# A change to a kernel

A Trainium2 kernel in Tile. Each change is traced through the code before it is run; then its result is given, and at the end why.

## The inputs

From the reference program:

~~~python
kernel_name = 'mk_adaln_d2_jaxref_r8_c41b63'
~~~

The reference program's inputs, by name, type and shape:

~~~text
L0_attn_x: float32 [8, 512, 128]
L0_attn_Wq: float32 [128, 128]
L0_attn_bq: float32 [128]
L0_attn_Aq: float32 [8, 128]
L0_attn_Bq: float32 [128, 8]
L0_attn_Wk: float32 [128, 128]
L0_attn_bk: float32 [128]
L0_attn_Ak: float32 [8, 128]
L0_attn_Bk: float32 [128, 8]
L0_attn_Wv: float32 [128, 128]
L0_attn_bv: float32 [128]
L0_attn_Av: float32 [8, 128]
L0_attn_Bv: float32 [128, 8]
L0_attn_Wo: float32 [128, 128]
L0_attn_bo: float32 [128]
L0_attn_Ao: float32 [8, 128]
L0_attn_Bo: float32 [128, 8]
L0_ffn_w_router: float32 [8, 128]
L0_ffn_W1: float32 [8, 512, 128]
L0_ffn_b1: float32 [8, 512]
L0_ffn_W2: float32 [8, 128, 512]
L0_ffn_b2: float32 [8, 128]
L0_ffn_Ws1: float32 [512, 128]
L0_ffn_bs1: float32 [512]
L0_ffn_Ws2: float32 [128, 512]
L0_ffn_bs2: float32 [128]
L0_c: float32 [8, 128]
L0_wmod: float32 [128, 768]
L1_attn_conv_w: float32 [128, 1, 4]
L1_attn_conv_b: float32 [128]
L1_attn_Win: float32 [128, 80]
L1_attn_b_in: float32 [80]
L1_attn_Wout: float32 [16, 128]
L1_attn_b_out: float32 [128]
L1_attn_A_log: float32 [16]
L1_ffn_dw_kernel: float32 [128, 1, 3]
L1_ffn_dw_bias: float32 [128]
L1_ffn_pw_w: float32 [128, 128]
L1_ffn_pw_b: float32 [128]
L1_ffn_router_w: float32 [8, 128]
L1_ffn_router_b: float32 [8]
L1_ffn_expert_w: float32 [8, 128, 128]
L1_ffn_expert_b: float32 [8, 128]
L1_ffn_out_w: float32 [128, 128]
L1_ffn_out_b: float32 [128]
L1_ffn_norm_w: float32 [128]
L1_ffn_ff_down_w: float32 [32, 128]
L1_ffn_ff_down_b: float32 [32]
L1_ffn_ff_up_w: float32 [128, 32]
L1_ffn_ff_up_b: float32 [128]
L1_c: float32 [8, 128]
L1_wmod: float32 [128, 768]
~~~

## The kernel

This version passes the check below. Parts that the changes do not touch are left out, as marked.

~~~python
import math
from contextlib import ExitStack
import concourse.bass as bass
import concourse.tile as tile
from concourse import mybir
from concourse.masks import make_identity
from concourse._compat import with_exitstack
from concourse.bass import IndirectOffsetOnAxis
FP = mybir.dt.float32
I32 = mybir.dt.int32
U32 = mybir.dt.uint32
AF = mybir.ActivationFunctionType
ALU = mybir.AluOpType
AX = mybir.AxisListType
PSUM = bass.MemoryType.PSUM
B, S, D = 8, 512, 128
P = 128
NC4 = S // P
NT = B * NC4
NE, NF = 8, 4
# ... lines 21 to 25 left out
BLK = 256
PB = (6, 2)
PC = tuple(n * NC4 for n in PB)
CAP = tuple(n * S for n in PB)
NBLK = tuple(2 * n * S // BLK + NE - 1 for n in PB)
def home(b):
    return (0, b) if b < PB[0] else (1, b - PB[0])
# ... lines 33 to 44 left out
        self.engine, self.pin = engine, pin
# ... lines 46 to 69 left out
):
    nc = tc.nc
    V, A, G, T, Q = nc.vector, nc.scalar, nc.gpsimd, nc.tensor, nc.sync
    const = ctx.enter_context(tc.tile_pool(name="const", bufs=1))
    stat = ctx.enter_context(tc.tile_pool(name="stat", bufs=4))
# ... lines 75 to 77 left out
        return const.tile(shape, FP, tag=name, name=name)
# ... lines 79 to 81 left out
    for b in range(B):
        xb = ct([P, NC4, D], f"x{b}")
        nc.sync.dma_start(out=xb, in_=x_in[b].rearrange("(c p) d -> p c d", p=P))
        xs.append(xb)
    ident = ct([P, P], "ident")
# ... lines 87 to 117 left out
    def col(name, i=0, n=1):
        a = COLS[name][0] + i
        return pc[:, a : a + n]
# ... lines 121 to 124 left out
    tri = ct([P, NE, NE], "tri")
# ... lines 126 to 128 left out
    ones = ct([P, P], "ones")
    V.memset(ones, 1.0)
    before = ct([P, P], "before")
# ... lines 132 to 158 left out
    ga_rows = ct([P, B, D], "ga_rows")
# ... lines 160 to 162 left out
    with tc.tile_pool(name="ps0", bufs=3, space=PSUM) as ps0:
# ... lines 164 to 217 left out
    def modulate(dst, pt, mod, ks, kc, b):
        A.activation(
# ... lines 220 to 222 left out
            bias=mod[:, ks, b : b + 1],
            scale=mod[:, kc, b : b + 1],
# ... lines 225 to 240 left out
    def ranks(p, pool, on):
        shape = [P, NC4, NE, NE]
        pj = p.unsqueeze(2).to_broadcast(shape)
        pe = p.unsqueeze(3).to_broadcast(shape)
        gt = pool.tile(shape, FP, tag="rk_gt", name="rk_gt", bufs=1)
        eq = pool.tile(shape, FP, tag="rk_eq", name="rk_eq", bufs=1)
        V.tensor_tensor(gt, pj, pe, ALU.is_gt)
        V.tensor_tensor(eq, pj, pe, ALU.is_equal)
        G.tensor_tensor(eq, eq, tri.unsqueeze(1).to_broadcast(shape), ALU.mult)
        on.tensor_tensor(gt, gt, eq, ALU.add)
        rk = pool.tile([P, NC4, NE], FP, tag="rk", name="rk")
        if on is V:
            V.tensor_reduce(rk, gt, AX.X, ALU.add)
        else:
            folded(rk, gt)
        return rk
    def bc8(t):
        return t.unsqueeze(2).to_broadcast([P, NC4, NE])
    def root_begin(r, var, eps, scale=None, on=None):
# ... lines 260 to 273 left out
    dram = ctx.enter_context(tc.tile_pool(name="rows", bufs=1, space=bass.MemoryType.DRAM))
    x_rows = [dram.tile([NE * CAP[h], D], FP, tag=f"x_rows{h}", name=f"x_rows{h}") for h in range(2)]
    y_rows = [dram.tile([NBLK[h] * BLK, D], FP, tag=f"y_rows{h}", name=f"y_rows{h}") for h in range(2)]
    g_rows = [dram.tile([NE, S], FP, tag=f"g_rows{b}", name=f"g_rows{b}") for b in range(B)]
# ... lines 278 to 287 left out
    pin = tc.keep_in_program_order
    V, A, G, Q = (InOrder(e, pin) for e in (V, A, G, Q))
# ... lines 290 to 292 left out
    with tc.tile_pool(name="at", bufs=2) as at, tc.tile_pool(name="sc", bufs=4, space=PSUM) as psc, tc.tile_pool(
        name="mx", bufs=2, space=PSUM
    ) as pmx:
# ... lines 296 to 303 left out
        def pair(name):
            return pmx.tile([P, 2, S], FP, tag="mx", name=name)
        def bank(name):
            return psc.tile([P, NC4, P], FP, tag="sc", name=name)
        def flat(ps):
            return ps.rearrange("p c t -> p (c t)")
# ... lines 310 to 340 left out
        def values(b):
            ht = batch[b]["ht"]
            ps = bank("pv")
# ... lines 344 to 385 left out
        def scores(t, half):
# ... lines 387 to 389 left out
            for i in range(2):
                j = 2 * half + i
                r = 32 * j
                ps = flat(bank("ps"))
                pin(
                    T.matmul(
                        ps, lhsT=kt[r : r + 32, kc * P : (kc + 1) * P], rhs=qt[r : r + 32, :], start=True, stop=True
# ... lines 397 to 405 left out
        def weigh(g, qc):
            b, m = g // 4, g % 4
            q = slice(P * qc, P * qc + P)
            ps = bank("av")
# ... lines 410 to 436 left out
        def channels_back(b):
# ... lines 438 to 443 left out
            wo = at.tile([P, D], FP, tag="wo", name="wo")
# ... lines 445 to 456 left out
        after = {}
# ... lines 458 to 496 left out
        def tokens(b, step):
# ... lines 498 to 504 left out
            elif step <= NC4:
# ... lines 506 to 508 left out
                A.activation(
# ... lines 510 to 512 left out
                    bias=chosen["nm"][:, c : c + 1],
                    scale=rs2[:, b * NC4 + c : b * NC4 + c + 1],
# ... lines 515 to 528 left out
        def route(b):
            h, j = home(b)
            hh, i4 = half[h], slice(NC4 * j, NC4 * j + NC4)
# ... lines 532 to 539 left out
        def choose(b, step):
            h, j = home(b)
            hh, i4 = half[h], slice(NC4 * j, NC4 * j + NC4)
# ... lines 543 to 549 left out
            elif step == 2:
                sm = stat.tile([P, NC4], FP, tag="sm4", name="sm4")
                V.tensor_reduce(sm, pr, AX.X, ALU.add)
                V.reciprocal(sm, sm)
                G.tensor_tensor(pr, pr, bc8(sm), ALU.mult)
            elif step == 3:
                chosen["rk"] = ranks(pr, fr, G)
            else:
                rk = chosen.pop("rk")
                sel = chosen[b] = fr.tile([P, NC4, NE], FP, tag="sel", name="sel")
                V.tensor_scalar(sel, rk, 2.0, None, ALU.is_lt)
                which = hh["which"][:, :, i4, :]
                for k in range(2):
                    V.tensor_scalar(which[:, k, :, :], rk, float(k), None, ALU.is_equal)
                G.tensor_tensor(hh["gate"][:, i4, 0:NE], sel, pr, ALU.mult)
                tmp = fr.tile([P, 2, NC4, NE], FP, tag="tmp", name="tmp")
                G.tensor_tensor(tmp, which, pr.unsqueeze(1).to_broadcast([P, 2, NC4, NE]), ALU.mult)
                folded(hh["gates"][:, :, i4], tmp)
        def place(b, step):
            h, j = home(b)
            hh, i4 = half[h], slice(NC4 * j, NC4 * j + NC4)
            if step == 0:
                sel = chosen[b]
                ps = bank("pcount")
                counts = [ps[:, k, 0 : NC4 * NE] for k in range(2)]
                for m, dst in zip((before, ones), counts):
                    pin(T.matmul(dst, lhsT=m, rhs=sel.rearrange("p c e -> p (c e)"), start=True, stop=True))
                cnt = fr.tile([P, 2, NC4 * NE], FP, tag="cnt", name="cnt")
                A.copy(cnt, ps[:, 0:2, 0 : NC4 * NE])
                chosen["cnt"] = cnt
            elif step == 1:
                cnt = chosen.pop("cnt")
                ahead, tot = (cnt[:, k, :].rearrange("p (c e) -> p e c", e=NE) for k in range(2))
                nxt = hh["next"]
# ... lines 584 to 587 left out
            else:
                inc = chosen.pop("inc")
                tmp = fr.tile([P, 2, NC4, NE], FP, tag="tmp", name="tmp")
                at_e = inc.rearrange("p e c -> p c e").unsqueeze(1).to_broadcast([P, 2, NC4, NE])
                G.tensor_tensor(tmp, hh["which"][:, :, i4, :], at_e, ALU.mult)
                folded(hh["xrows"][:, :, i4], tmp)
                ux = chosen["ux", b] = fr.tile([P, 2, NC4], U32, tag="ux", name="ux")
                G.tensor_copy(ux, hh["xrows"][:, :, i4])
        def scatter(b, n):
            h, _ = home(b)
# ... lines 598 to 608 left out
        def table(h, step):
            hh, n, j = half[h], NBLK[h], CAP[h] // BLK
            shape = [P, n, NE]
            def tt(m, name):
                return fr.tile([P, NBLK[0] * NE], FP, tag=name, name=name, bufs=1)[:, 0:m]
            if step == 0:
                own = stat.tile([P, NE], FP, tag="own", name="own")
                V.scalar_tensor_tensor(own, count[:, 0:NE], -float(CAP[h]), hh["next"], ALU.mult, ALU.add)
                cmp = tt(NE * j, "cmp").rearrange("p (e j) -> p e j", j=j)
                steps = stat.tile([P, CAP[0] // BLK], FP, tag="steps", name="steps")[:, 0:j]
                V.tensor_scalar(steps, count[:, 0:j], float(BLK), None, ALU.mult)
                V.tensor_tensor(
                    cmp,
                    own.unsqueeze(2).to_broadcast([P, NE, j]),
                    steps.unsqueeze(1).to_broadcast([P, NE, j]),
                    ALU.is_gt,
                )
                ends = stat.tile([P, NE], FP, tag="ends", name="ends")
                V.tensor_reduce(ends, cmp, AX.X, ALU.add)
                cmp = tt(NE * NE, "cmp").rearrange("p (e j) -> p e j", j=NE)
                V.tensor_tensor(cmp, ends.unsqueeze(1).to_broadcast([P, NE, NE]), tri, ALU.mult)
                ahead = stat.tile([P, NE], FP, tag="ahead", name="ahead")
                V.tensor_reduce(ahead, cmp, AX.X, ALU.add)
                V.tensor_tensor(ends, ends, ahead, ALU.add)
                V.tensor_scalar(ahead, ahead, float(BLK), None, ALU.mult)
                V.scalar_tensor_tensor(hh["shift"], count[:, 0:NE], -float(CAP[h]), ahead, ALU.mult, ALU.add)
                blocks["ends"] = ends
            elif step == 1:
                cmb = blocks["cmb"] = tt(n * NE, "cmb").rearrange("p (n e) -> p n e", e=NE)
                V.tensor_tensor(
                    cmb,
                    count[:, 0:n].unsqueeze(2).to_broadcast(shape),
                    blocks.pop("ends").unsqueeze(1).to_broadcast(shape),
# ... lines 642 to 644 left out
                V.tensor_reduce(of, cmb, AX.X, ALU.add)
                V.tensor_scalar(of, of, float(NE - 1), None, ALU.min)
                V.tensor_copy(hh["of"], of)
                V.tensor_tensor(
                    cmb, of.unsqueeze(2).to_broadcast(shape), count[:, 0:NE].unsqueeze(1).to_broadcast(shape), ALU.is_equal
                )
            elif step == 2:
                wide = tt(n * NE, "wide").rearrange("p (n e) -> p n e", e=NE)
                V.tensor_tensor(wide, blocks["cmb"], hh["shift"].unsqueeze(1).to_broadcast(shape), ALU.mult)
                row0 = tt(n, "of")
                V.tensor_reduce(row0, wide, AX.X, ALU.add)
                V.scalar_tensor_tensor(row0, count[:, 0:n], float(BLK), row0, ALU.mult, ALU.subtract)
                V.tensor_scalar(row0, row0, float(NE * CAP[h] - BLK), None, ALU.min)
                V.tensor_copy(hh["row0"], row0)
            else:
                f = step - 3
                wide = tt(n * NE, "wide").rearrange("p (n e) -> p n e", e=NE)
                b1 = col("b1", 0, NE * NF).rearrange("p (e f) -> p f e", f=NF)
                G.tensor_tensor(wide, blocks["cmb"], b1[:, f : f + 1, :].to_broadcast(shape), ALU.mult)
                folded(hh["bias"][:, :, f], wide)
        def rows_back(h):
            hh = half[h]
            shape = [P, 2, PC[h], NE]
            tmp = fr.tile([P, 2 * PC[0] * NE], FP, tag="tmph", name="tmph", bufs=1)[:, 0 : 2 * PC[h] * NE]
            tmp = tmp.rearrange("p (k c e) -> p k c e", k=2, e=NE)
            V.tensor_tensor(
                tmp, hh["which"], hh["shift"].unsqueeze(1).unsqueeze(1).to_broadcast(shape), ALU.mult
            )
            yr = stat.tile([P, 2, PC[0]], FP, tag="yr", name="yr", bufs=1)[:, :, 0 : PC[h]]
            V.tensor_reduce(yr, tmp, AX.X, ALU.add)
            V.tensor_tensor(hh["yrows"], yr, hh["xrows"], ALU.add)
        def fill(h, i, n):
            wide = x_rows[h].rearrange("(p r) d -> p (r d)", p=P).rearrange("p (k s) -> p k s", s=P)
            Q.dma_start(out=wide[:, i : i + n, :], in_=zeros.unsqueeze(1).to_broadcast([P, n, P]))
        fills = [(h, i) for h in range(2) for i in range(0, NE * CAP[h] * D // P // P, 16)]
        for k, (h, i) in enumerate(fills):
            at_slot(2 * k, lambda h=h, i=i: fill(h, i, 16))
        steps = [(tokens, i) for i in range(NC4 + 2)] + [(turn,), (route,)]
        steps += [(choose, i) for i in range(5)] + [(place, i) for i in range(3)] + [(scatter, i) for i in range(2 * NC4)]
        when_slot = (51, 54, 55, 56, 57, 58, 62, 64, 66, 68, 70, 72, 76, 78, 80, 82)
        when_slot += tuple(84 + 2 * i for i in range(2 * NC4))
        for b in range(B - 1):
            for (do, *args), s in zip(steps, when_slot):
                at_slot(32 * b + s, lambda do=do, b=b, args=args: do(b, *args))
        for i in range(TABLE):
            at_slot(32 * PB[0] + 52 + (4 * i if i < 3 else 2 * i + 6), lambda i=i: table(0, i))
        def slot(s):
# ... lines 692 to 698 left out
            for do in after.get(s, []):
                do()
# ... lines 701 to 703 left out
        def when(t, do, *args):
            events.setdefault(t, []).append(lambda: do(*args))
        def lt(shape, name, tag=None, bufs=1):
            return lw.tile(shape, FP, tag=tag or name, name=name, bufs=bufs)
        def b4(b):
            return slice(NC4 * b, NC4 * b + NC4)
        shared, turned = {}, {}
        def routed(h, i):
            def fetch(it):
                e, r = (
                    nc.values_load(
# ... lines 715 to 718 left out
                        skip_runtime_bounds_check_because="held to the last one by a minimum",
                    )
                    for name, most in (("of", NE - 1), ("row0", NE * CAP[h] - BLK))
# ... lines 722 to 724 left out
                Q.dma_start(out=it["xg"], in_=x_rows[h][bass.ds(r, BLK), :].rearrange("(c p) d -> p c d", p=P))
                it["w1"] = fr.tile([P, NF * P], FP, tag="w1b", name="w1b", bufs=3)
                Q.dma_start(out=it["w1"], in_=w1t[:, bass.ds(e, 1), :].rearrange("p o f -> p (o f)"))
            def fetch_2(it):
                it["w2"] = fr.tile([P, NF, D], FP, tag="w2b", name="w2b", bufs=3)
                Q.dma_start(
# ... lines 731 to 733 left out
            def turn_in(it):
                ps = bank("pxt")
                for c in range(2):
                    pin(T.transpose(ps[:, c, :], it["xg"][:, c, :], ident))
                it["x"] = fw.tile([P, BLK], FP, tag="xt", name="xt")
                V.tensor_copy(it["x"], flat(ps)[:, 0:BLK])
            def leave(it, py):
                yb = fw.tile([P, 2, D], FP, tag="yb", name="yb", bufs=3)
                A.copy(yb, py[:, 0:2, :])
                Q.dma_start(
                    out=y_rows[h][BLK * i : BLK * (i + 1), :].rearrange("(c p) d -> p c d", p=P), in_=yb
                )
            return {
# ... lines 747 to 751 left out
                "bias": lambda f: half[h]["bias"][:, i, f : f + 1],
            }
        def everyone(b, i):
            h, j = home(b)
            hh = half[h]
            def fetch(it):
                if i == 0:
                    turned[b] = fw.tile([P, S], FP, tag="hl", name="hl", bufs=3)
                    Q.dma_start(out=turned[b], in_=h_chan[b])
                it["w1"], it["w2"] = ws1, ws2
                it["x"] = turned[b][:, BLK * i : BLK * (i + 1)]
            def turn_in(it):
                pg = bank("pgt")
                c0 = NC4 * j + 2 * i
                for c in range(2):
                    pin(T.transpose(pg[0 : NE + 1, c, :], hh["gate"][:, c0 + c, :], ident))
                it["gt"] = fw.tile([NE + 1, BLK], FP, tag="gt", name="gt", bufs=3)
                V.tensor_copy(it["gt"], flat(pg)[0 : NE + 1, 0:BLK])
            def first(it, py):
                for c in range(2):
                    pin(
                        T.matmul(
                            py[:, c, :],
                            lhsT=it["gt"][:, c * P : (c + 1) * P],
                            rhs=b2_sb,
                            start=(c == 0),
                            stop=False,
                            skip_group_check=True,
                        )
                    )
            def leave(it, py):
                if i == 0:
                    shared[b] = lt([P, NC4, D], "sh", bufs=B)
                A.copy(shared[b][:, 2 * i : 2 * i + 2, :], py[:, 0:2, :])
            it = {
                "fetch": fetch,
                "fetch_2": lambda it: None,
                "turn_in": turn_in,
                "leave": leave,
                "bias": lambda f: col("bs1", f),
                "shared": True,
            }
            it["first"] = lambda py: first(it, py)
            return it
        def up(it):
            ph = pair("ph").rearrange("p a (b t) -> p (a b) t", t=BLK)
            for f in range(NF):
                pin(T.matmul(ph[:, f, :], lhsT=it["w1"][:, f * P : (f + 1) * P], rhs=it["x"], start=True, stop=True))
            it["hid"] = fw.tile([P, NF, BLK], FP, tag="hid", name="hid")
            for f in range(NF):
                A.activation(it["hid"][:, f, :], ph[:, f, :], AF.Gelu_apprx_tanh, bias=it["bias"](f))
        def down(it):
            py = bank("pyb")
# ... lines 805 to 819 left out
        def gather(b, n):
            c, k = n // 2, n % 2
            h, j = home(b)
            if n == 0:
                gathered[b] = lt([P, 2, NC4, D], "yg", bufs=3)
# ... lines 825 to 832 left out
        def combine(b):
            h, j = home(b)
            acc, yg = shared[b], gathered.pop(b)
# ... lines 836 to 841 left out
            V.tensor_tensor(acc, acc, sb_rows[:, b : b + 1, :].to_broadcast([P, NC4, D]), ALU.mult)
            V.tensor_tensor(xs[b], xs[b], acc, ALU.add)
            stats(xs[b], mv3, b)
        k1 = {}
        def row_tiles(src, dst):
            for b0 in range(0, B, 4):
                pg = bank("prow")
                for b in range(b0, b0 + 4):
                    pin(
                        T.matmul(
                            pg[:, b - b0, :], lhsT=src[:, b : b + 1].to_broadcast([P, P]), rhs=ident, start=True, stop=True
                        )
                    )
                A.copy(dst[b0 // 4], pg)
        def fours(rows):
            return [rows[:, b0 : b0 + 4, :] for b0 in range(0, B, 4)]
        def scaled_rows(k, c, dst):
            g = stat.tile([P, B], FP, tag="mag", name="gcol")
            V.tensor_scalar(g, mod1[:, k, :], col(c), None, ALU.mult)
            row_tiles(g, fours(dst))
        def norm_row():
            pg = bank("pnw")
            pin(T.matmul(pg[:, 0, :], lhsT=col("norm_w").to_broadcast([P, P]), rhs=ident, start=True, stop=True))
            k1["nw"] = lt([P, D], "nw")
            A.copy(k1["nw"], pg[:, 0, :])
        def states_1():
            rep = lt([16, 8, 16], "rep")
            V.tensor_copy(rep, ident[0:16, 0:16].unsqueeze(1).to_broadcast([16, 8, 16]))
            pr = flat(bank("prep"))
            pin(
                T.matmul(
                    pr[:, 0 : 6 + D], lhsT=rep.rearrange("n b m -> n (b m)"), rhs=ssm_sb, start=True, stop=True
                )
            )
            sr = k1["sr"] = lt([P, 6 + D], "sr")
            V.tensor_copy(sr, pr[:, 0 : 6 + D])
            hm = lt([P, 2], "hm")
            V.tensor_reduce(hm, ident.rearrange("p (s h n) -> p h s n", h=2, n=16), AX.XY, ALU.add)
# ... lines 880 to 889 stand in the diff
                c = slice(16 * h, 16 * h + 16)
                V.tensor_copy(wip[:, 0, h, c], win_sb[:, 0:16])
                for k in (1, 2):
                    two = win_sb[:, 32 * k - 16 : 32 * k + 16].rearrange("p (n two) -> p n two", two=2)
# ... lines 894 to 900 stand in the diff
            small = k1["small"] = lt([P, 1], "small")
            V.tensor_scalar(small, an, -A_EPS, None, ALU.is_gt)
            large = lt([P, 1], "large")
            V.tensor_scalar(large, small, -1.0, 1.0, ALU.mult, ALU.add)
            asm = k1["asm"] = lt([P, 1], "asm")
            V.tensor_mul(asm, an, small)
            inva = k1["inva"] = lt([P, 1], "inva")
# ... lines 908 to 925 stand in the diff
                V.tensor_scalar(pwk[:, t, :], l1w_sb[:, 0, :], col("dw_k", t), None, ALU.mult)
            pp = flat(bank("ppb"))
            pin(T.matmul(pp[:, 0:1], lhsT=l1w_sb[:, 0, :], rhs=col("dw_bias"), start=True, stop=True))
            pwb = k1["pwb"] = lt([P, 1], "pwb")
            V.tensor_add(pwb, pp[:, 0:1], col("pw_b"))
        held = {}
        def centre(b, mv, rs, v):
            r = rs[:, b4(b)]
            root_end(r, v)
            nm = stat.tile([P, NC4], FP, tag="nm", name="nm")
            V.scalar_tensor_tensor(nm, mv[:, b4(b), 0], -1.0, r, ALU.mult, ALU.mult)
            xh = lt([P, NC4, D], "xh", bufs=2)
            for c in range(NC4):
                A.activation(
                    xh[:, c, :], xs[b][:, c, :], AF.Identity, bias=nm[:, c : c + 1], scale=r[:, c : c + 1]
                )
            return xh
        def channels(b, xh, ks, kc, lead, tail):
            hq = lt([P, S + 2], "hq", bufs=3)
            if lead:
                G.memset(hq[:, 0:lead], 0.0)
            if tail:
                G.memset(hq[:, lead + S : lead + S + tail], 0.0)
            pt = bank("ptn")
            for c in range(NC4):
# ... lines 951 to 957 stand in the diff
            held["xh", b] = centre(b, mv3, rs3, held.pop(("v3", b)))
            G.tensor_tensor(xs[b], xs[b], gab_rows[:, b : b + 1, :].to_broadcast([P, NC4, D]), ALU.add)
        def ssm_channels(b):
            held["hp", b] = channels(b, held.pop(("xh", b)), 0, 1, 1, 1)
        def ssm_conv(b):
            hp, n = held.pop(("hp", b)), S - 1
            xc = lt([P, S], "xc", bufs=2)
            G.memset(xc[:, n:S], 0.0)
            V.tensor_scalar(xc[:, 0:n], hp[:, 0:n], col("conv_w", 0), col("conv_b"), ALU.mult, ALU.add)
            for k in range(1, 4):
                V.scalar_tensor_tensor(
                    xc[:, 0:n], hp[:, k : k + n], col("conv_w", k), xc[:, 0:n], ALU.mult, ALU.add
                )
            held["xc", b] = xc
# ... lines 972 to 1049 stand in the diff
                    T.matmul(
                        py[:, c, :], lhsT=held["ci"][r, c * P : (c + 1) * P], rhs=wo[r, :], start=True, stop=True
# ... lines 1052 to 1057 stand in the diff
            held["v4", b] = root_begin(rs4[:, b4(b)], mv4[:, b4(b), 1], 1e-5)
        def ffn_centre(b):
            held["xh", b] = centre(b, mv4, rs4, held.pop(("v4", b)))
            G.tensor_tensor(xs[b], xs[b], cb_rows[:, b : b + 1, :].to_broadcast([P, NC4, D]), ALU.add)
        def ffn_channels(b):
            held["hq", b] = channels(b, held.pop(("xh", b)), 3, 4, 2, 0)
        def ffn_pointwise(b):
            hq = held.pop(("hq", b))
            pw = flat(bank("pw"))
            for t in range(3):
                pin(T.matmul(pw, lhsT=k1["pwk"][:, t, :], rhs=hq[:, t : t + S], start=(t == 0), stop=(t == 2)))
            x1 = flat(lt([P, NC4, D], "x1", tag="sh", bufs=B))
            sl = lt([P, S], "sl", tag="xc", bufs=2)
            A.activation(sl, pw, AF.Silu, bias=k1["pwb"])
            G.tensor_tensor(x1, hq[:, 2 : S + 2], sl, ALU.add)
            x1s[b] = x1
        def ffn_logits(b):
            x1 = x1s[b]
            pl = bank("pl1")
            for c in range(NC4):
                pin(
                    T.matmul(
                        pl[:, c, 0:NE], lhsT=x1[:, c * P : (c + 1) * P], rhs=wrout_sb[:, 1, :], start=True, stop=True
                    )
                )
# ... lines 1083 to 1098 stand in the diff
        def ffn_gates_out(b):
            pg = flat(bank("pgt1"))
            for c in range(NC4):
                pin(T.transpose(pg[0:NE, c * P : (c + 1) * P], ffn[b]["gate"][:, c, :], ident))
# ... lines 1103 to 1121 stand in the diff
                pin(
                    T.matmul(
                        ffn[b]["r"][:, c, :],
                        lhsT=x[:, c * P : (c + 1) * P],
                        rhs=w,
                        start=(start and c == 0),
                        stop=stop,
                        skip_group_check=True,
                    )
                )
        def expert_in(b, e):
            pe = flat(bank("pe"))
            pin(T.matmul(pe, lhsT=l1w_sb[:, 2 + e, :], rhs=x1s[b], start=True, stop=True))
            ye = ek.tile([P, S], FP, tag="ye", name="ye", bufs=5)
            A.activation(ye, pe, AF.Silu, bias=col("eb", e))
# ... lines 1137 to 1151 stand in the diff
            f["ss"] = stat.tile([P, NC4], FP, tag="ss4", name="ss4")
            sq = ek.tile([P, D], FP, tag="sq", name="sq", bufs=1)
            for c in range(NC4):
                A.activation(sq, f["r"][:, c, :], AF.Square, accum_out=f["ss"][:, c : c + 1])
        def rms_root(b):
            f = ffn[b]
            f["rr"] = stat.tile([P, NC4], FP, tag="rr4", name="rr4")
            f["v"] = root_begin(f["rr"], f["ss"], 1e-6, 1.0 / D)
        def rms_scale(b):
            f = ffn[b]
            root_end(f["rr"], f["v"])
            h2 = f["h2"] = ek.tile([P, NC4, D], FP, tag="h2", name="h2", bufs=1)
            for c in range(NC4):
                V.scalar_tensor_tensor(h2[:, c, :], f["r"][:, c, :], f["rr"][:, c : c + 1], k1["nw"], ALU.mult, ALU.mult)
        def rms_turn(b):
            f = ffn[b]
            pt = bank("ph2")
            for c in range(NC4):
                pin(T.transpose(pt[:, c, :], f["h2"][:, c, :], ident))
            f["h2t"] = flat(lt([P, NC4, D], "h2t", tag="sh", bufs=B))
            A.copy(f["h2t"], flat(pt))
            f["diag"] = ek.tile([P, D], FP, tag="diag", name="diag", bufs=4)
            V.tensor_scalar(f["diag"], ident, mod1[:, 5, b : b + 1], None, ALU.mult)
            f["up"] = ek.tile([32, D], FP, tag="futg", name="futg", bufs=4)
            V.tensor_tensor(f["up"], fut_sb, mpads[b // 4][0:32, b % 4, :], ALU.mult)
        def ff_down(b):
            f = ffn[b]
            pf = flat(bank("pf"))
            pin(T.matmul(pf[0:32, :], lhsT=fdt_sb, rhs=f["h2t"], start=True, stop=True))
            f["ff"] = ek.tile([32, S], FP, tag="ff", name="ff", bufs=4)
            A.activation(f["ff"], pf[0:32, :], AF.Gelu, bias=fdb_sb)
        def ff_up(b):
            f = ffn[b]
            pu = bank("pu")
            for c in range(NC4):
                q = slice(c * P, (c + 1) * P)
                pin(
                    T.matmul(
                        pu[:, c, :], lhsT=f["h2t"][:, q], rhs=f["diag"], start=(c == 0), stop=False, skip_group_check=True
                    )
                )
            for c in range(NC4):
                q = slice(c * P, (c + 1) * P)
                pin(
                    T.matmul(
                        pu[:, c, :], lhsT=f["ff"][:, q], rhs=f["up"], start=False, stop=True, skip_group_check=True
                    )
                )
# ... lines 1200 to 1207 stand in the diff
            when(t, do, last, *args)
        for i in range(TABLE):
            when(22 + i, table, 1, i)
        when(21, rows_back, 0)
        when(29, rows_back, 1)
        when(6, row_tiles, mod1[:, 2, :], fours(ga_rows))
        when(7, scaled_rows, 2, "b_out", gab_rows)
        when(13, row_tiles, mod0[:, 5, :], fours(sb_rows))
        when(14, scaled_rows, 5, "ff_up_b", cb_rows)
        when(10, row_tiles, mod1[:, 5, :], mpads[0:2])
        when(11, norm_row)
        when(23, states_1)
        when(26, states_2)
        when(28, pointwise)
# ... lines 1222 to 1273 stand in the diff
        LAST = 2 * STEPS + 8
        at_slot(LAST - 3, lambda: work[0]["fetch"](work[0]))
        at_slot(LAST - 2, lambda: (work[0]["fetch_2"](work[0]), work[1]["fetch"](work[1])))
        at_slot(LAST - 1, lambda: (work[1]["fetch_2"](work[1]), work[2]["fetch"](work[2])))
        for s in range(min(after), LAST):
            slot(s)
        ate_cm.__exit__(None, None, None)
        lw_cm = tc.tile_pool(name="lw", bufs=1, reuse_waits="tile")
        lw = lw_cm.__enter__()
        fw_cm = tc.tile_pool(name="fw", bufs=2, reuse_waits="tile")
        fw = fw_cm.__enter__()
        slots = iter(range(LAST, max(after) + 1))
        for i in range(-1, n + 1):
# ... lines 1287 to 1293 left out
            if 0 <= i + 1 < n:
                work[i + 1]["turn_in"](work[i + 1])
            if 0 <= i < n:
                up(work[i])
            if 0 <= i < n - 3:
                work[i + 3]["fetch"](work[i + 3])
            if i >= 1:
                down(work[i - 1])
            if 0 <= i < n - 2:
                work[i + 2]["fetch_2"](work[i + 2])
            if i < n:
                for do in events.pop(i, []):
                    do()
# ... lines 1307 to 1310 left out
        er_cm = tc.tile_pool(name="er", bufs=1, side="right", reuse_waits="tile")
        er = er_cm.__enter__()
        for t in sorted(events):
            for do in events[t]:
                do()
# ... lines 1316 to 1318 left out
def kernel(**inputs):
# ... lines 1320 to 1331 left out
    columns = {
        "bq": q("bq"), "bk": q("bk"), "bv": q("bv"), "bo": q("bo"), "bs2": f("bs2"), "conv_b": s("conv_b"),
# ... lines 1334 to 1336 left out
        "conv_w": s("conv_w").reshape(D, 4), "dw_k": g("dw_kernel").reshape(D, 3),
    }
    b_in = s("b_in")
    arrays = {
# ... lines 1341 to 1343 left out
        "lora": np.stack([q("A" + n) for n in "qkvo"] + [q("B" + n).T for n in "qkvo"], axis=1),
# ... lines 1345 to 1361 left out
    feeds, args = {}, []
    for name, v in arrays.items():
        v = np.ascontiguousarray(v)
        feeds[f"in_{name}"] = v
        args.append(nc.dram_tensor(f"in_{name}", v.shape, mybir.dt.from_np(v.dtype), kind="ExternalInput").ap())
    args.append(nc.dram_tensor("out_0", (B, S, D), FP, kind="ExternalOutput").ap())
    with tile.TileContext(nc) as tc:
        tile_adaln_two_blocks(tc, *args)
    r = run(nc, [feeds], core_ids=[0])
    return r.results[0]["out_0"]
~~~

## The check

Each version is built for the chip and then run in the instruction-level simulator with its race detector on. The run must end, and the outputs must be finite and agree with the reference within bounds. A version can fail by a data race, a semaphore race, a deadlock, NaN or inf, wrong values, a read of memory that it has not written, or a refusal by the build. The simulator fills memory that was never written with NaN and refuses most reads of bytes that still belong to an earlier tile. Tile gives a tile its slot at its first write; tiles of one tag take their slots in the order in which the code first writes them, while other ready work may be reordered; a deadlock over slots is found when the kernel is built.

## Change 1, to the kernel above

~~~diff
--- before.py
+++ after.py
@@ -880,10 +880,10 @@
             wop = k1["wop"] = lt([P, 2, D], "wop")
             for h in range(2):
                 V.tensor_scalar(wop[:, h, :], sr[:, 6:], hm[:, h : h + 1], None, ALU.mult)
-            bias = k1["bias"] = lt([P, 2, 3], "sbias")
-            V.tensor_copy(bias[:, 0, 0:1], sr[:, 1:2])
-            V.tensor_add(bias[:, 0, 1:3], sr[:, 2:5:2], sr[:, 3:6:2])
-            V.tensor_scalar(bias[:, 0, 1:3], bias[:, 0, 1:3], 0.5, None, ALU.mult)
+            bias = k1["bias"] = lt([P, 3], "sbias")
+            V.tensor_copy(bias[:, 0:1], sr[:, 1:2])
+            V.tensor_add(bias[:, 1:3], sr[:, 2:5:2], sr[:, 3:6:2])
+            V.tensor_scalar(bias[:, 1:3], bias[:, 1:3], 0.5, None, ALU.mult)
             wip = k1["wip"] = lt([P, 3, 2, 32], "wip")
             V.memset(wip, 0.0)
             for h in range(2):
@@ -894,7 +894,7 @@
                     V.tensor_add(wip[:, k, h, c], two[:, :, 0], two[:, :, 1])
                     V.tensor_scalar(wip[:, k, h, c], wip[:, k, h, c], 0.5, None, ALU.mult)
         def states_2():
-            sr, wip, bias = k1["sr"], k1["wip"], k1["bias"]
+            sr = k1["sr"]
             an = k1["an"] = lt([P, 1], "an")
             A.activation(an, sr[:, 0:1], AF.Exp)
             V.tensor_scalar(an, an, -1.0, None, ALU.mult)
@@ -908,18 +908,6 @@
             V.scalar_tensor_tensor(inva, an, large, small, ALU.mult, ALU.add)
             V.reciprocal(inva, inva)
             V.tensor_mul(inva, inva, large)
-            taps = k1["taps"] = lt([P, 4, 3, 2, 32], "taps")
-            for t in range(4):
-                V.tensor_scalar(taps[:, t, :, :, :], wip, col("conv_w", t), None, ALU.mult)
-            pb = flat(bank("pcb"))
-            for k in range(3):
-                for h in range(2):
-                    pin(
-                        T.matmul(
-                            pb[0:32, k : k + 1], lhsT=wip[:, k, h, :], rhs=col("conv_b"), start=(h == 0), stop=(h == 1)
-                        )
-                    )
-            V.tensor_add(bias[0:32, 1, :], bias[0:32, 0, :], pb[0:32, 0:3])
         def pointwise():
             pwk = k1["pwk"] = lt([P, 3, D], "pwk")
             for t in range(3):
@@ -951,7 +939,8 @@
                 pin(T.transpose(pt[:, c, :], xh[:, c, :], ident))
             modulate(hq[:, lead : lead + S], pt, mod1, ks, kc, b)
             return hq
-        PAIRS = (PB[0] // 2, PB[1] // 2)
+        GB = B // 2
+        GR = 32 * GB // 2
         def ssm_root(b):
             held["v3", b] = root_begin(rs3[:, b4(b)], mv3[:, b4(b), 1], 1e-5)
         def ssm_centre(b):
@@ -972,78 +961,66 @@
         def ssm_project(h, s):
             if s == 0:
                 for name in ("dl", "bi", "ci"):
-                    held[name] = lt([P, S], name)[0 : 32 * PAIRS[h], :]
-                    if h == 1:
-                        G.memset(held[name][:, S - 1 : S], 0.0)
-            steps, n = [], S
+                    held[name] = lt([GR, S], name)
+            ps = flat(bank("pj"))
             for i in range(2):
-                b = h * PB[0] + 2 * s + i
-                if h == 0:
-                    steps.append((k1["wip"][:, :, i, :], held.pop(("xc", b))))
-                else:
-                    n = S - 1
-                    hp = held.pop(("hp", b))
-                    steps += [(k1["taps"][:, t, :, i, :], hp[:, t : t + n]) for t in range(4)]
-            ps = flat(bank("pj"))
-            for t, (w, x) in enumerate(steps):
+                xc = held.pop(("xc", h * GB + 2 * s + i))
                 for k in range(3):
                     pin(
                         T.matmul(
-                            ps[32 * k : 32 * k + 32, 0:n],
-                            lhsT=w[:, k, :],
-                            rhs=x,
-                            start=(t == 0),
-                            stop=(t == len(steps) - 1),
+                            ps[32 * k : 32 * k + 32, :],
+                            lhsT=k1["wip"][:, k, i, :],
+                            rhs=xc,
+                            start=(i == 0),
+                            stop=(i == 1),
                         )
                     )
             for k, name in enumerate(("dl", "bi", "ci")):
-                A.copy(held[name][32 * s : 32 * s + 32, 0:n], ps[32 * k : 32 * k + 32, 0:n])
-        def both(h, do):
-            q = 32 * PAIRS[h]
-            if h == 0:
-                do(slice(0, S), k1["bias"][0:q, 0, :])
+                A.copy(held[name][32 * s : 32 * s + 32, :], ps[32 * k : 32 * k + 32, :])
+        def chained(name, tag=None):
+            held[name] = lt([GR, S], name, tag=tag)
+            return held[name]
+        def of_states(name, i=0):
+            return k1[name][0:GR, i : i + 1]
+        def chain_1(h, step):
+            dl = held["dl"]
+            if step == 0:
+                V.tensor_scalar(dl, dl, of_states("bias"), None, ALU.add)
+                u = chained("u")
+                V.scalar_tensor_tensor(u, dl, -1.0, dl, ALU.mult, ALU.min)
             else:
-                do(slice(0, S - 1), k1["bias"][0:q, 1, :])
-                do(slice(S - 1, S), k1["bias"][0:q, 0, :])
-        def chained(h, name):
-            held[name] = lt([P, S], name)[0 : 32 * PAIRS[h], :]
-            return held[name]
-        def of_states(h, name):
-            return k1[name][0 : 32 * PAIRS[h], :]
-        def chain_1(h):
-            dl = held["dl"]
-            both(h, lambda c, b: V.tensor_scalar(dl[:, c], dl[:, c], b[:, 0:1], None, ALU.add))
-            u = chained(h, "u")
-            V.scalar_tensor_tensor(u, dl, -1.0, dl, ALU.mult, ALU.min)
-            A.activation(u, u, AF.Exp)
-            A.activation(u, u, AF.Ln, bias=ones[0 : 32 * PAIRS[h], 0:1])
-        def chain_2(h):
+                u = held["u"]
+                A.activation(u, u, AF.Exp)
+                A.activation(u, u, AF.Ln, bias=ones[0:GR, 0:1])
+        def chain_2(h, step):
             dl, u = held["dl"], held["u"]
-            V.scalar_tensor_tensor(dl, dl, 0.0, u, ALU.max, ALU.add)
-            ab = chained(h, "ab")
-            A.activation(ab, dl, AF.Exp, scale=of_states(h, "an"))
-            da = chained(h, "da")
-            G.tensor_scalar(da, dl, of_states(h, "asm"), None, ALU.mult)
-            ts = chained(h, "ts")
-            G.tensor_scalar(ts, da, 1.0 / 6.0, 0.5, ALU.mult, ALU.add)
-            G.tensor_tensor(ts, ts, da, ALU.mult)
-            G.tensor_scalar(ts, ts, 1.0, of_states(h, "small"), ALU.add, ALU.mult)
+            if step == 0:
+                V.scalar_tensor_tensor(dl, dl, 0.0, u, ALU.max, ALU.add)
+                da = chained("da")
+                G.tensor_scalar(da, dl, of_states("asm"), None, ALU.mult)
+                ts = chained("ts")
+                G.tensor_scalar(ts, da, 1.0 / 6.0, 0.5, ALU.mult, ALU.add)
+                G.tensor_tensor(ts, ts, da, ALU.mult)
+                G.tensor_scalar(ts, ts, 1.0, of_states("small"), ALU.add, ALU.mult)
+            else:
+                A.activation(chained("ab"), dl, AF.Exp, scale=of_states("an"))
         def chain_3(h):
-            bs = chained(h, "bs")
-            V.tensor_scalar(bs, held["ab"], -1.0, of_states(h, "inva"), ALU.add, ALU.mult)
+            bs = chained("bs", "da")
+            V.tensor_scalar(bs, held["ab"], -1.0, of_states("inva"), ALU.add, ALU.mult)
             V.tensor_add(bs, bs, held["ts"])
-            bi = held["bi"]
-            both(h, lambda c, b: V.scalar_tensor_tensor(bs[:, c], bi[:, c], b[:, 1:2], bs[:, c], ALU.add, ALU.mult))
+            V.scalar_tensor_tensor(bs, held["bi"], of_states("bias", 1), bs, ALU.add, ALU.mult)
         def chain_4(h):
-            hh = held["u"]
+            hh, ci = held["u"], held["ci"]
             V.tensor_tensor_scan(hh, held["ab"], held["bs"], 0.0, ALU.mult, ALU.add)
-            ci = held["ci"]
-            both(h, lambda c, b: V.scalar_tensor_tensor(ci[:, c], ci[:, c], b[:, 2:3], hh[:, c], ALU.add, ALU.mult))
+            V.scalar_tensor_tensor(ci, ci, of_states("bias", 2), hh, ALU.add, ALU.mult)
+        def out_weights(h):
+            for b in range(h * GB, h * GB + GB):
+                r = slice(32 * (b % GB // 2), 32 * (b % GB // 2) + 32)
+                wo = held["wo", b] = lt([P, D], "wo1", bufs=GB)
+                G.tensor_tensor(wo[r, :], k1["wop"][r, b % 2, :], ga_rows[r, b, :], ALU.mult)
         def ssm_out(b):
-            h, j = home(b)
-            r = slice(32 * (j // 2), 32 * (j // 2) + 32)
-            wo = lt([P, D], "wo1", bufs=2)
-            V.tensor_tensor(wo[r, :], k1["wop"][r, j % 2, :], ga_rows[r, b, :], ALU.mult)
+            r = slice(32 * (b % GB // 2), 32 * (b % GB // 2) + 32)
+            wo = held.pop(("wo", b))
             py = bank("py1")
             for c in range(NC4):
                 pin(
@@ -1052,6 +1029,7 @@
                     )
                 )
             V.tensor_add(xs[b], xs[b], py)
+        def ssm_stats(b):
             stats(xs[b], mv4, b)
         x1s, ffn = {}, {}
         def ffn_root(b):
@@ -1083,16 +1061,31 @@
             lg = stat.tile([P, NC4, NE], FP, tag="prob", name="lg")
             V.tensor_tensor(lg, pl[:, :, 0:NE], rb_sb.unsqueeze(1).to_broadcast([P, NC4, NE]), ALU.add)
             ffn[b] = {"lg": lg}
-        def ffn_gates(b):
+        def ffn_ranks(b):
+            lg = ffn[b]["lg"]
+            shape = [P, NC4, NE, NE]
+            pj, pe = lg.unsqueeze(2).to_broadcast(shape), lg.unsqueeze(3).to_broadcast(shape)
+            gt = ffn[b]["gt"] = lw.tile(shape, FP, tag="rk_gt", name="rk_gt", bufs=2)
+            eq = ffn[b]["eq"] = lw.tile(shape, FP, tag="rk_eq", name="rk_eq", bufs=2)
+            V.tensor_tensor(eq, pj, pe, ALU.is_equal)
+            G.tensor_tensor(eq, eq, tri.unsqueeze(1).to_broadcast(shape), ALU.mult)
+            V.tensor_tensor(gt, pj, pe, ALU.is_gt)
+        def ffn_chosen(b):
             f = ffn[b]
-            lg = f["lg"]
-            rk = ranks(lg, lw, V)
-            z = stat.tile([P, NC4, NE], FP, tag="ex", name="z")
+            lg, gt = f["lg"], f.pop("gt")
+            V.tensor_tensor(gt, gt, f.pop("eq"), ALU.add)
+            rk = f["rk"] = lt([P, NC4, NE], "rk", bufs=4)
+            V.tensor_reduce(rk, gt, AX.X, ALU.add)
+            z = f["z"] = lt([P, NC4, NE], "z", bufs=4)
             V.scalar_tensor_tensor(z, rk, 2.0, lg, ALU.is_lt, ALU.mult)
             sm = stat.tile([P, NC4], FP, tag="sm4", name="sm4")
             V.tensor_reduce(sm, z, AX.X, ALU.add)
             V.scalar_tensor_tensor(z, lg, 2.0, bc8(sm), ALU.mult, ALU.subtract)
-            A.activation(z, z, AF.Tanh, scale=0.5)
+        def ffn_tanh(b):
+            A.activation(ffn[b]["z"], ffn[b]["z"], AF.Tanh, scale=0.5)
+        def ffn_gates(b):
+            f = ffn[b]
+            z, rk = f.pop("z"), f.pop("rk")
             V.tensor_scalar(z, z, 1.0, 0.5, ALU.add, ALU.mult)
             gate = f["gate"] = stat.tile([P, NC4, NE], FP, tag="gate1", name="gate1")
             V.scalar_tensor_tensor(gate, rk, 2.0, z, ALU.is_lt, ALU.mult)
@@ -1103,19 +1096,17 @@
             gt = lt([NE, S], "gt1", bufs=2)
             A.copy(gt, pg[0:NE, :])
             Q.dma_start(out=g_rows[b], in_=gt)
-        def ffn_spread(b):
-            ffn[b]["g"] = []
-            for i in range(0, NE, 2):
-                gb = er.tile([P, 2, S], FP, tag="gb", name="gb", bufs=5)
-                Q.dma_start(out=gb, in_=g_rows[b][i : i + 2, :].partition_broadcast(P))
-                ffn[b]["g"].append(gb)
-        def sums_on_pool(b):
-            return b >= 3
+        def ffn_spread(b, i):
+            g = ffn[b].setdefault("g", [])
+            gb = er.tile([P, 2, S], FP, tag="gb", name="gb", bufs=5)
+            Q.dma_start(out=gb, in_=g_rows[b][2 * i : 2 * i + 2, :].partition_broadcast(P))
+            g.append(gb)
+        def sums_before(b):
+            return b < B - 1
         def ffn_residual(b):
             f = ffn[b]
             xb = ek.tile([P, S], FP, tag="x1b", name="x1b", bufs=2)
             A.activation(xb, x1s[b], AF.Identity, bias=col("out_b"))
-            f["r"] = pair("r").rearrange("p a (c d) -> p (a c) d", d=D)[:, 0:NC4, :]
             f["xb"] = xb
         def add_up(b, x, w, start, stop):
             for c in range(NC4):
@@ -1137,15 +1128,22 @@
             ffn[b]["ye", e] = ye
         def expert_gate(b, e):
             f = ffn[b]
-            t = f["t", e] = er.tile([P, S], FP, tag="t", name="t", bufs=4)
+            t = f["t", e] = er.tile([P, S], FP, tag="t", name="t", bufs=5)
             V.tensor_tensor(t, f.pop(("ye", e)), f["g"][e // 2][:, e % 2, :], ALU.mult)
-            if e % 2 == 1 and sums_on_pool(b):
-                G.tensor_tensor(t, f.pop(("t", e - 1)), t, ALU.add)
+            if sums_before(b):
+                n = 1
+                while n < 4 and (e + 1) % (2 * n) == 0:
+                    G.tensor_tensor(t, f.pop(("t", e - n)), t, ALU.add)
+                    n *= 2
+        def all_eight(b):
+            V.tensor_tensor(ffn[b]["t", NE - 1], ffn[b].pop(("t", 3)), ffn[b]["t", NE - 1], ALU.add)
+        def sum_begin(b):
+            f = ffn[b]
+            f["r"] = pair("r").rearrange("p a (c d) -> p (a c) d", d=D)[:, 0:NC4, :]
+            add_up(b, f.pop("xb"), ident, True, False)
         def expert_sum(b, e):
             f = ffn[b]
-            if e == 0:
-                add_up(b, f.pop("xb"), ident, True, False)
-            if ("t", e) in f and (e % 2 == 1 or not sums_on_pool(b)):
+            if ("t", e) in f:
                 add_up(b, f.pop(("t", e)), l1w_sb[:, 1, :], False, e == NE - 1)
         def rms_squares(b):
             f = ffn[b]
@@ -1200,8 +1198,9 @@
             V.tensor_add(xs[b], xs[b], pu)
             Q.dma_start(out=out[b].rearrange("(c p) d -> p c d", p=P), in_=xs[b])
         work = [routed(0, i) for i in range(NBLK[0])]
-        work += [everyone(b, i) for b in range(B) for i in range(BLK // P)]
+        work += [everyone(b, i) for b in range(PB[0]) for i in range(BLK // P)]
         work += [routed(1, i) for i in range(NBLK[1])]
+        work += [everyone(b, i) for b in range(PB[0], B) for i in range(BLK // P)]
         n = len(work)
         last = B - 1
         for (do, *args), t in zip(steps, (7, 9, 9, 10, 10, 11, 12, *range(13, 30))):
@@ -1222,52 +1221,61 @@
         t0 = NBLK[0] + 1
         for k in range(2 * PC[0]):
             when(t0 + (3 * k) // 10, gather, k // 8, k % 8)
-        for b, t in enumerate((36, 38, 41, 43, 46, 48)):
-            when(t, combine, b)
-            when(t + 1, ssm_root, b)
-            when(t + 2, ssm_centre, b)
-            when(t + 3, ssm_channels, b)
-            when(t + 4, ssm_conv, b)
-            if b % 2:
-                when(t + 5, ssm_project, 0, b // 2)
-        for i, do in enumerate((chain_1, chain_2, chain_3, chain_4)):
-            when(54 + i, do, 0)
-        lead_in = (ffn_root, ffn_centre, ffn_channels, ffn_pointwise, ffn_logits, ffn_gates, ffn_gates_out)
-        for b in range(PB[0]):
-            t = 58 + b // 2
-            when(t, ssm_out, b)
-            for i, do in enumerate(lead_in):
-                when(t + 1 + i + (b // 2 if i > 3 else 0), do, b)
+        normal = (combine, ssm_root, ssm_centre, ssm_channels, ssm_conv)
+        lead_in = (
+            ssm_out, ssm_stats, ffn_root, ffn_centre, ffn_channels, ffn_pointwise, ffn_logits, ffn_ranks, ffn_chosen,
+            ffn_tanh, ffn_gates, ffn_gates_out,
+        )
+        when_long, when_short = (0, 0, 1, 2, 3, 4, 5, 6, 7, 7, 8, 9), (0, 1, 2, 3, 4, 5, 7, 8, 9, 10, 11, 12)
+        def chain(h, t, every):
+            for i, (do, *args) in enumerate(((chain_1, 0), (chain_1, 1), (chain_2, 0), (chain_2, 1), (chain_3,), (chain_4,))):
+                when(t + every * i, do, h, *args)
+        for b, t in enumerate((36, 38, 40, 42, 45, 47)):
+            for i, do in enumerate(normal):
+                when(t + i, do, b)
+        when(44, ssm_project, 0, 0)
+        when(47, ssm_project, 0, 1)
+        when(40, out_weights, 0)
+        chain(0, 48, 1)
+        when(56, ssm_project, 1, 0)
+        for b in range(GB):
+            for i, do in zip(when_long, lead_in):
+                when(54 + b // 2 + i, do, b)
         for k in range(2 * PC[1]):
-            when(n + 1 + k, gather, PB[0] + k // 8, k % 8)
-        for b, t in ((6, n + 11), (7, n + 20)):
-            when(t, combine, b)
-            when(t + 1, ssm_root, b)
-            when(t + 2, ssm_centre, b)
-            when(t + 4, ssm_channels, b)
-        when(n + 27, ssm_project, 1, 0)
-        for i, do in enumerate((chain_1, chain_2, chain_3, chain_4)):
-            when(n + 28 + 2 * i, do, 1)
-        for b in range(PB[0], B):
-            t = n + 36 + 2 * (b - PB[0])
-            when(t, ssm_out, b)
-            for i, do in enumerate(lead_in):
-                when(t + 1 + i, do, b)
-        base = [n + 3 + NE * b for b in range(B)]
+            when(n - 2 + k // 3, gather, PB[0] + k // 8, k % 8)
+        for b, t in ((6, n + 1), (7, n + 4)):
+            for i, do in enumerate(normal):
+                when(t + i, do, b)
+        when(n + 5, out_weights, 1)
+        when(n + 9, ssm_project, 1, 1)
+        chain(1, n + 10, 1)
+        for b in range(GB, B):
+            for i, do in zip(when_short, lead_in):
+                when(n + 17 + (0, 1, 6, 12)[b - GB] + i, do, b)
+        base = [n + 2 + NE * b for b in range(B)]
         for b in range(B):
             t = base[b]
-            when(max(t - 3, n + 3), ffn_spread, b)
+            for i in range(NE // 2):
+                when(max(t - 3 + 2 * i, n + 2), ffn_spread, b, i)
+            when(t - 1, ffn_residual, b)
             for e in range(NE):
-                if e == 0:
-                    when(t, ffn_residual, b)
                 when(t + e, expert_in, b, e)
-                when(t + e + 2, expert_gate, b, e)
-                when(t + e + 4, expert_sum, b, e)
-            when(t + 12, rms_squares, b)
-            when(t + 13, rms_root, b)
-            when(t + 14, rms_scale, b)
-            when(t + 16, rms_turn, b)
-        for bs, t in ((range(4), base[3] + 18), (range(4, 7), base[6] + 17), ((7,), base[7] + 17)):
+                when(t + e + 3, expert_gate, b, e)
+            if sums_before(b):
+                when(t + 12, all_eight, b)
+                when(t + 14, sum_begin, b)
+                when(t + 14, expert_sum, b, NE - 1)
+                late = 15
+            else:
+                when(t + 2, sum_begin, b)
+                for e in range(NE):
+                    when(t + e + 4, expert_sum, b, e)
+                late = 12
+            when(t + late, rms_squares, b)
+            when(t + late + 1, rms_root, b)
+            when(t + late + 2, rms_scale, b)
+            when(t + late + 4, rms_turn, b)
+        for bs, t in ((range(4), base[3] + 20), (range(4, 7), base[6] + 20), ((7,), base[7] + 18)):
             for b in bs:
                 when(t, ff_down, b)
                 when(t + 1 + (b - bs[0]), ff_up, b)
~~~

### Trace

1. The hunks, in order.
- `sbias` shrinks to [P,3]; `states_2` loses `taps`, bank `pcb` and the second bias row.
- Groups become `GB`=4 batches and `GR`=64 partitions. `ssm_project` always reads `xc`. The chains are split into steps, and `bs` takes tag `da`.
- `out_weights` builds `wo1` (bufs 4) on GpSimd; `ssm_stats` is split off.
- Gating is split into four stages: `rk_gt`/`rk_eq` bufs 2, `rk`/`z` bufs 4.
- `ffn_spread` issues one DMA per call. Tag `t` gets bufs 5 and a tree sum. PSUM `r` is taken in `sum_begin`.
- `work` is reordered and the event times are new.

2. Work order. NBLK=(31,15), n=62. Indices: routed(0) 0..30, everyone(0..5) 31..42, routed(1) 43..57, everyone(6,7) 58..61. `down(work[i-1])` completes `shared[b]` at i=33+2b for b<6, at 60 for b=6 and at 62 for b=7. `combine` runs at 36,38,40,42,45,47,63,66, always later. The first routed(1) fetch is at i=40. The last batch's 24 steps end at 29 and `table(1)` starts at 22; `TABLE` is left out, and `table` shows 3+NF steps.

3. Gathers. For half 0 the last gather per batch falls at 34,36,38,41,43,46, each before its `combine`. `yg` (3 slots): b3 begins at 39, after b0 leaves at 36. Half 1 runs at 60..65, after the last `y_rows[1]` store at i=58. b6 ends at 62 and b7 at 65, ahead of 63 and 66.

4. Tag `xc`, bufs 2. Convs run at 40,42,44,46,49,51,67,70; projects at 44,47,56,71. At 44 the registration order is conv(2), centre(3), project(0,0), so a third `xc` is written in code while xc0 and xc1 are still held. Does this form a cycle?
- `G.memset(xc[:, n:S])` and the VectorE ops behind it wait for xc0's release.
- xc0's readers are the project matmuls. They need `wip`, xc0, xc1 and a `sc` bank whose readers precede conv(2) in code.
- No PE instruction lies between conv(2) and the project.
- The project's `A.copy` sits behind centre(3), but releasing `xc` does not need it.

The body of `InOrder` is left out. It is applied engine by engine, and on that reading this is a stall that PE clears. xc4 and xc5 leave at 56, before `sl` at 58,59; `sl` for b4 comes at 84.

5. `dl`, `bi`, `ci`, bufs 1. Group 0 is filled at 44 and 47 (rows 0:32, 32:64, all S columns) and chained at 48..53. `ssm_out` reads `ci` at 54,54,55,55, and project(1,0) rebinds `held["ci"]` at 56. Group 1 is filled at 56 and 71, chained at 72..77 and read at 79,80,85,91. `xc` index `h*4+2s+i` lands in rows 32s with `wip[:,k,i,:]`; `ssm_out` reads `r=32*(b%4//2)` with `wop[r,b%2]`. For b=7: s=1, i=1, r=32:64, half 1, which matches. `start=(i==0)` opens each k in its own quadrant of `pj`; the Trainium skill, PSUM — Partial Sum Buffer, states that groups in different quadrants of a bank are independent.

6. Values. `xc` already carries `conv_b` and a zero last column, so only the plain bias row applies to every column, and all three columns of `bias` are written in `states_1`. `bs` in tag `da`: the readers of `da` are GpSimd ops at step 50, and `bs` is written at 52. Group 1's `da` follows the scan at 53. `ab` is written at 51, after `dl` is finished at 50.

7. `wo1`. Four tiles at 40, read at 54,55; four more at 67. `ga_rows` is written at 6 and `wop` at 23. All three operands are SBUF on the same slice `r`, so GpSimd touches no PSUM, and the matmul reads only `wo[r,:]`.

8. Lead-in for b0..3. Centre 56,56,57,57; channels 57,57,58,58; pointwise 58,58,59,59; logits 59,59,60,60; ranks 60,60,61,61; chosen and tanh 61,61,62,62; gates_out 63,63,64,64. Within a step lower b comes first: at 57 both channels free `xh` (2) before centre(2,3), and at 61 chosen(0,1) frees `rk_gt`/`rk_eq` before ranks(2,3). `prob`, `gate1`, `rk` and `z` need at most 4. The first use of `ek` is at 63 and of `er` at 64, after the loop, where `er` is open. The opening of `ek` is left out.

9. Tag `sh`, 8 slots. x1 comes at 58,58,59,59,84,85,90,96 and leaves at 71+8b. h2t comes at 83+8b and leaves from 109. At 61: four x1 and two shared, 6. At 99: x1 4..7 and h2t 0..2, 7. At 107: three x1 and four h2t, 7. A slot is always spare.

10. `gb`, 5 slots, base t=64+8b. Spreads at t-3,t-1,t+1,t+3 for b>=1 and at 64,64,65,67 for b0, releases at t+4,6,8,10, so four are live at most. `g_rows` precedes each spread: b0 63 before 64, b4 91 before 93, b7 103 before 117. `ye` lives three steps, four of five slots.

11. Tree sum. e=1 pops t0; e=3 pops t2 then t1; e=5 pops t4; e=7 pops t6 then t5; `all_eight` adds t3 into t7. Each expert counts once, and all use `l1w_sb[:,1,:]`, so summing first is linear. The peak is t3,t5,t6,t7 at t+10; the previous t7 left at t+6. For b7 each `t` lasts one step beside b6's t3 and t7.

12. `x1b`, 2 slots: written at t-1, read at t+14, and the batch after next writes at t+15, one step later. `r` in `mx` (2 slots) lives t+14..t+17. With u=base[7], b5 holds u-2..u+1, b7 u+2..u+14 and b6 u+6..u+9, two at most. `sum_begin` is registered before `expert_sum`; only c==0 starts, the other three chunks overwrite on cleared bits, and the sums then add.

13. Tail. `h2` (1 slot): b6 turns at u+11 and b7 scales at u+14. rms_turn(3) at base[3]+19 precedes `ff_down` at +20. `diag` for b4 at base[3]+27 follows `ff_up` at +21..24. b7 turns at u+16 and goes down at u+18.

14. Space per partition. `lw` loses 3072 B (`taps`) and 2048 B (`bs`), and gains 2048+1024+384+512 B; `er` gains 2048 B. The net is under 1 KiB, and the total cannot be formed from the printed lines.

15. Weighing. No step reached a fault. The riskiest new access is the third `xc` at step 44, closed by `when(44, ssm_project, 0, 0)`, whose matmuls depend on nothing queued behind the waiting memset. A space refusal is the smaller remaining risk. The forecast is a pass.

Verdict before the run: it passes the check (chance of passing: 77 in 100).

### Result

The version passed the check. It also gave the right result on a Trainium2 chip.

## Why change 1 passed

A near version produced NaN or inf:

~~~text
NonfiniteError: g_rows4_281 has 131072 nan elements, 100%
~~~

From that version to this one:

~~~diff
--- before.py
+++ after.py
@@ -1199,6 +1199,7 @@
             Q.dma_start(out=out[b].rearrange("(c p) d -> p c d", p=P), in_=xs[b])
         work = [routed(0, i) for i in range(NBLK[0])]
-        work += [everyone(b, i) for b in range(B) for i in range(BLK // P)]
+        work += [everyone(b, i) for b in range(PB[0]) for i in range(BLK // P)]
         work += [routed(1, i) for i in range(NBLK[1])]
+        work += [everyone(b, i) for b in range(PB[0], B) for i in range(BLK // P)]
         n = len(work)
         last = B - 1
@@ -1242,14 +1243,14 @@
                 when(54 + b // 2 + i, do, b)
         for k in range(2 * PC[1]):
-            when(n + 1 + k // 2, gather, PB[0] + k // 8, k % 8)
-        for b, t in ((6, n + 6), (7, n + 10)):
+            when(n - 2 + k // 3, gather, PB[0] + k // 8, k % 8)
+        for b, t in ((6, n + 1), (7, n + 4)):
             for i, do in enumerate(normal):
                 when(t + i, do, b)
         when(n + 5, out_weights, 1)
-        when(n + 16, ssm_project, 1, 1)
-        chain(1, n + 17, 1)
+        when(n + 9, ssm_project, 1, 1)
+        chain(1, n + 10, 1)
         for b in range(GB, B):
             for i, do in zip(when_short, lead_in):
-                when(n + 23 + (0, 1, 5, 9)[b - GB] + i, do, b)
+                when(n + 17 + (0, 1, 6, 12)[b - GB] + i, do, b)
         base = [n + 2 + NE * b for b in range(B)]
         for b in range(B):
~~~

The tightest place among batches 4 to 7 is `g_rows[4]`. `ffn_gates_out` writes it, and `ffn_spread` reads it back with `partition_broadcast(P)`. The events after the loop are emitted in `sorted(events)` order, and within a step in the order of registration, so the write has to be emitted before the first read; a read emitted first has no writer to wait for. This rule comes from the code, and the check fills never-written memory with NaN.

With n=62, `base[4]` is 96, so batch 4 spreads at 93, 95, 97, 99 in both versions. `ffn_gates_out` is last in `lead_in`, offset 12 in `when_short`. Here `when(n + 17 + (0, 1, 6, 12)[b - GB] + i, do, b)` puts it at 91, two steps ahead of 93. Batches 5, 6, 7 write at 92, 97, 103 against first reads at 101, 109, 117.

The near version had `n + 23 + (0, 1, 5, 9)`, which puts batch 4's write at 97, after the spreads at 93 and 95. The message fits: `g_rows4_281 has 131072 nan elements`, and 128×2×512 = 131072 is one broadcast spread, likely the one at 93. Batch 5 wrote at 98, before 101, so it was safe there. The near version on a chip: not run; nothing would have written those bytes by then.

The trace in hindsight. Step 10 decided it: "b4 91 before 93" is the margin the near version loses. Step 15 ranked the third `xc` as riskiest and did not name this two-step margin.

False: step 9, "h2t comes at 83+8b", holds for b<7; b7 comes at 136, not 139. Step 10, `ye` in "four of five slots": each `expert_gate` is registered before the `expert_in` of its step, so three are live. Step 12, `x1b` "read at t+14", holds for b<7; b7 reads it in `sum_begin` at t+2. None of these changes the outcome.

Steps 2, 4 and 8 rested on left-out lines (`TABLE`, `InOrder`, the opening of `ek`). The pass settles the `xc` slot cycle at step 44 and the space total of step 14.

To carry over. When a change retimes stages in a table of steps, compute for every batch the step that writes a DRAM staging tile and the step of its first read, and compare them in emission order. Check first the batch whose producer was moved to a later group while its consumer kept a fixed stride.
